# A change to a kernel

A Trainium2 kernel in Tile for eight cores. Each change is traced through the code before it is run; then its result is given, and at the end why.

## The inputs

From the reference program:

~~~python
kernel_name = 'mk_flamingo_gated_d1_seqx_r8_bfdcf2'
~~~

The reference program's inputs, by name, type and shape, before any split over the cores:

~~~text
x: bfloat16 [4, 256, 128]
ctx_1024: bfloat16 [4, 256, 128]
g_xattn: bfloat16 [1]
g_ffn: bfloat16 [1]
L0_xattn_wq: bfloat16 [128, 128]
L0_xattn_bq: bfloat16 [128]
L0_xattn_wk: bfloat16 [128, 128]
L0_xattn_bk: bfloat16 [128]
L0_xattn_wv: bfloat16 [128, 128]
L0_xattn_bv: bfloat16 [128]
L0_xattn_wo: bfloat16 [128, 128]
L0_xattn_bo: bfloat16 [128]
L0_xattn_pos_bias: bfloat16 [256, 256]
L0_xattn_gamma: bfloat16 [128]
L0_xattn_beta: bfloat16 [128]
L0_xattn_w1: bfloat16 [128, 512]
L0_xattn_b1: bfloat16 [512]
L0_xattn_w2: bfloat16 [512, 128]
L0_xattn_b2: bfloat16 [128]
L0_ffn_w12: bfloat16 [8, 512, 128]
L0_ffn_w3: bfloat16 [8, 128, 256]
L0_ffn_gate_w: bfloat16 [8, 128]
~~~

## The kernel

This version passes the check below.

~~~python
import ml_dtypes
import numpy as np
import concourse.bass as bass
from concourse import mybir
from concourse.masks import make_identity
F32 = mybir.dt.float32
BF = mybir.dt.bfloat16
F16 = mybir.dt.float16
A = mybir.AluOpType
AF = mybir.ActivationFunctionType
X = mybir.AxisListType.X
EPS = 1e-5
LN_SHIFT = 56
def input_shard_spec():
    return {
        "x": (("core_a", "core_b"), None, None),
        "ctx_1024": (("core_a", "core_b"), None, None),
        "L0_ffn_w12": (("core_a", "core_b", "hbm"), None, None),
        "L0_ffn_w3": (("core_a", "core_b", "hbm"), None, None),
    }
def kernel(tc, ins, outs):
    nc = tc.nc
    ET = mybir.EngineType
    with tc.sbuf_pool(name="sb", bufs=1) as sb, tc.psum_pool(name="ps", bufs=1) as pp:
        with tc.manual_schedule(engines={ET.PE, ET.Activation, ET.DVE}):
            every = body(tc, nc, ins, sb, pp)
        nc.sync.dma_start(
            out=outs[0].rearrange("b (p h) f -> p b (h f)", h=2), in_=every[:].rearrange("p (b h) f -> p b (h f)", h=2)
        )
def body(tc, nc, ins, sb, pp):
    V, S, G, T = nc.vector, nc.scalar, nc.gpsimd, nc.tensor
    col = lambda n: ins[n][:].rearrange("(p o) -> p o", o=1)
    row = lambda n: ins[n][:].rearrange("(o f) -> o f", o=1)
    t_ = lambda n, shape, dt=BF: sb.tile(shape, dt, name=n)
    bank = lambda b, n, shape, dt=F32: pp.tile(shape, dt, name=n, tag=f"b{b}")
    def load(eng, n, shape, src):
        t = t_(n, shape)
        eng.dma_start(out=t[:], in_=src)
        return t
    def mm(o, l, r, start=False, stop=False):
        T.matmul(o, l, r, start=start, stop=stop)
    pid = nc.vector.partition_id()
    half = nc.vector.snap(pid % 2)
    xt = load(nc.sync, "xt", [128, 2, 128], ins["x"][0].rearrange("(p h) d -> p h d", h=2))
    cx = load(S, "cx", [128, 2, 128], ins["ctx_1024"][0].rearrange("(p h) d -> p h d", h=2))
    wk = load(nc.sync, "wk", [128, 128], ins["L0_xattn_wk"][:, :])
    pb = load(S, "pb", [128, 2, 256], ins["L0_xattn_pos_bias"].rearrange("(p h) j -> p h j", h=2))
    S.preload_act_table_set("natural_log_exp_and_others")
    bq = load(nc.sync, "bq", [128, 1], col("L0_xattn_bq"))
    wq = load(nc.sync, "wq", [128, 128], ins["L0_xattn_wq"][:, :])
    wv = load(nc.sync, "wv", [128, 128], ins["L0_xattn_wv"][:, :])
    wo = load(nc.sync, "wo", [128, 128], ins["L0_xattn_wo"][:, :])
    w12 = load(nc.sync, "w12", [128, 2, 2, 128], ins["L0_ffn_w12"][0].rearrange("(c p t) d -> p c t d", c=2, t=2))
    w3 = load(nc.sync, "w3", [128, 128, 2], ins["L0_ffn_w3"][0].rearrange("d (p t) -> d p t", t=2))
    w1 = load(nc.sync, "w1", [128, 128, 4], ins["L0_xattn_w1"].rearrange("d (p t) -> d p t", t=4))
    w2 = load(nc.sync, "w2", [128, 4, 128], ins["L0_xattn_w2"].rearrange("(p t) d -> p t d", t=4))
    gw = load(nc.sync, "gw", [8, 128], ins["L0_ffn_gate_w"][:, :])
    cst = t_("cst", [128, 1], F32)
    V.memset(cst[:], EPS)
    eps = cst[:, 0:1]
    ones = t_("ones", [128, 128])
    V.memset(ones[:], 1.0)
    onesm = t_("onesm", [128, 128])
    V.memset(onesm[:], 1.0 / 128)
    def const_pair(v):
        hi = float(np.float32(np.array(v, ml_dtypes.bfloat16)))
        return hi, v - hi
    def mean_tile(n, v):
        t = t_(n, [128, 128])
        hi, lo = const_pair(2 * v)
        V.memset(t[0:64, :], hi)
        V.memset(t[64:128, :], lo)
        return t
    E1 = mean_tile("E1", EPS)
    E2 = mean_tile("E2", EPS * EPS)
    em = t_("em", [128, 2, 128])
    for i, v in enumerate(const_pair(EPS / 128)):
        V.memset(em[:, i, :], v)
    idn = t_("idn", [128, 128])
    make_identity(nc, idn[:])
    M2 = t_("M2", [128, 257])
    G.memset(M2[:], -1.0)
    G.affine_select(out=M2[:], in_=M2[:], compare_op=A.is_ge, fill=0.0, base=1 + 31, pattern=[[-1, 257]], channel_multiplier=2)
    G.affine_select(out=M2[:], in_=M2[:], compare_op=A.is_ge, fill=0.0, base=31 - 1, pattern=[[1, 257]], channel_multiplier=-2)
    bv = load(G, "bv", [1, 128], row("L0_xattn_bv"))
    gg = t_("gg", [128, 2])
    G.dma_start(out=gg[:, 0:1], in_=ins["g_xattn"][:].partition_broadcast(128))
    G.dma_start(out=gg[:, 1:2], in_=ins["g_ffn"][:].partition_broadcast(128))
    gamma = load(G, "gamma", [128, 1], col("L0_xattn_gamma"))
    beta = load(G, "beta", [128, 1], col("L0_xattn_beta"))
    bo = load(G, "bo", [128, 1], col("L0_xattn_bo"))
    b1 = load(G, "b1", [1, 512], row("L0_xattn_b1"))
    b2 = load(G, "b2", [128, 1], col("L0_xattn_b2"))
    st = t_("st", [128, 2, 6], F32)
    mv = t_("mv", [128, 2, 2], F32)
    for i in range(2):
        V.bn_stats(st[:, i, :], xt[:, i, :])
    for i in range(2):
        V.bn_aggr(mv[:, i, :], st[:, i, :])
    lnv = t_("lnv", [128, 2], F32)
    rstd = t_("rstd", [128, 2], F32)
    S.activation(lnv[:], mv[:, :, 1], AF.Ln, bias=eps)
    S.activation(rstd[:], lnv[:], AF.Exp, scale=-0.5)
    xc = t_("xc", [128, 2, 128])
    for i in range(2):
        V.tensor_scalar(xc[:, i, :], xt[:, i, :], mv[:, i, 0:1], None, A.subtract)
    embp = [bank(i, f"embp{i}", [128, 128]) for i in range(2)]
    dg = t_("dg", [128, 2, 128], F16)
    embT = t_("embT", [128, 256])
    for i in range(2):
        mm(embp[i][:], cx[:, i, :], idn[:], start=True)
    for i in range(2):
        V.tensor_scalar(dg[:, i, :], idn[:], rstd[:, i : i + 1], None, A.mult)
        mm(embp[i][:], xc[:, i, :], dg[:, i, :], stop=True)
        S.copy(embT[:, 128 * i : 128 * i + 128], embp[i][:])
    w = t_("w", [128, 256])
    V.tensor_tensor(w[:], pb[:].rearrange("p h j -> p (h j)")[:, bass.ds(half * 256, 256)], M2[:, bass.ds(1 - half, 256)], A.mult)
    nmw = t_("nmw", [128, 1], F32)
    V.tensor_reduce(nmw[:], w[:], axis=X, op=A.min)
    ew = t_("ew", [128, 128, 2])
    S.activation(ew[:].rearrange("p a b -> p (a b)"), w[:], AF.Exp, bias=nmw[:], scale=-1.0)
    embO = t_("embO", [128, 128])
    V.tensor_copy(embO[:], embT[:, bass.ds(half * 128, 128)])
    kTp = bank(2, "kTp", [128, 256])
    mm(kTp[:], wk[:], embT[:], start=True, stop=True)
    kp = [bank(b, f"kp{b}", [128, 128]) for b in (3, 1)]
    for i in range(2):
        mm(kp[i][:], embT[:, 128 * i : 128 * i + 128], wk[:], start=True)
    qp = bank(0, "qp", [128, 128])
    mm(qp[:], wq[:], embO[:], start=True, stop=True)
    C = t_("C", [128, 128])
    G.tensor_tensor(C[:], idn[:], onesm[:], A.subtract)
    mk = t_("mk", [128, 1], F32)
    V.reduce_max(mk[:], kTp[:], axis=X)
    nbq = t_("nbq", [128, 1], F32)
    G.tensor_scalar(nbq[:], bq[:], -1.0, None, A.mult)
    eq = t_("eq", [128, 128], F32)
    S.activation(eq[:], qp[:], AF.Exp, scale=-1.0, bias=nbq[:])
    ewp = bank(5, "ewp", [128, 2, 128], BF)
    for i in range(2):
        T.transpose(ewp[:, i, :], ew[:, :, i], idn[:])
    dmk = t_("dmk", [128, 128])
    V.tensor_scalar(dmk[:], idn[:], mk[:], -1.0, A.mult, A.mult)
    V.tensor_scalar(eq[:], eq[:], 1.0, 2.0**-LN_SHIFT, A.add, A.mult)
    ewT = t_("ewT", [128, 2, 128])
    S.copy(ewT[:], ewp[:])
    vp = bank(4, "vp", [128, 2, 128])
    for i in range(2):
        mm(vp[:, i, :], ones[0:1, :], bv[:], start=True)
        mm(vp[:, i, :], embT[:, 128 * i : 128 * i + 128], wv[:], stop=True)
    for i in range(2):
        mm(kp[i][:], ones[:], dmk[:], stop=True)
    ek = t_("ek", [128, 2, 128])
    vb = t_("vb", [128, 2, 128])
    S.activation(ek[:, 0, :], kp[0][:], AF.Exp)
    S.activation(ek[:, 1, :], kp[1][:], AF.Exp)
    S.copy(vb[:], vp[:])
    sig = t_("sig", [128, 128], F32)
    V.reciprocal(sig[:], eq[:])
    ekv = t_("ekv", [128, 2, 128])
    denp = bank(0, "denp", [128, 128])
    nump = bank(2, "nump", [128, 128])
    wtp = bank(6, "wtp", [128, 6, 128], BF)
    for i in range(4):
        T.transpose(wtp[:, i, :], w12[:, i // 2, i % 2, :], idn[:])
    for i in range(2):
        mm(denp[:], ek[:, i, :], ewT[:, i, :], start=i == 0, stop=i == 1)
    for i in range(2):
        V.tensor_tensor(ekv[:, i, :], ek[:, i, :], vb[:, i, :], A.mult)
        mm(nump[:], ekv[:, i, :], ewT[:, i, :], start=i == 0, stop=i == 1)
    lnd = t_("lnd", [128, 128], F32)
    S.activation(lnd[:], denp[:], AF.Ln, scale=2.0**LN_SHIFT)
    rden = t_("rden", [128, 128])
    S.activation(rden[:], lnd[:], AF.Exp, scale=-1.0)
    wos = t_("wos", [128, 1], F32)
    V.reduce_sum(wos[:], wo[:], axis=X)
    ns = t_("ns", [128, 128])
    V.tensor_tensor(ns[:], sig[:], nump[:], A.mult)
    yT = t_("yT", [128, 128])
    V.tensor_tensor(yT[:], ns[:], rden[:], A.mult)
    G.tensor_scalar(wos[:], wos[:], 1.0 / 128, None, A.mult)
    woc = t_("woc", [128, 128])
    G.tensor_scalar(woc[:], wo[:], wos[:], None, A.subtract)
    gam = t_("gam", [128, 1], F32)
    G.tensor_copy(gam[:], gamma[:])
    tg = t_("tg", [128, 2], F32)
    S.activation(tg[:], gg[:], AF.Exp, scale=2.0)
    G.tensor_scalar(tg[:], tg[:], 1.0, None, A.add)
    V.reciprocal(tg[:], tg[:])
    G.tensor_scalar(tg[:], tg[:], -2.0, 1.0, A.mult, A.add)
    w2s = t_("w2s", [128, 4], F32)
    V.reduce_sum(w2s[:], w2[:], axis=X)
    G.tensor_scalar(w2s[:], w2s[:], 1.0 / 128, None, A.mult)
    w2c = t_("w2c", [128, 4, 128])
    for i in range(2):
        G.tensor_scalar(w2c[:, i, :], w2[:, i, :], w2s[:, i : i + 1], None, A.subtract)
    bb = t_("bb", [128, 1])
    G.tensor_tensor(bb[:], beta[:], b2[:], A.add)
    tgg = t_("tgg", [128, 1], F32)
    G.tensor_tensor(tgg[:], tg[:, 0:1], gam[:], A.mult)
    bet = t_("bet", [128, 1], F32)
    G.tensor_copy(bet[:], beta[:])
    tgb = t_("tgb", [128, 1])
    G.tensor_tensor(tgb[:], tg[:, 0:1], bet[:], A.mult)
    tgbB = tgb[:, 0:1].to_broadcast([128, 128])
    dgt = t_("dgt", [128, 128], F16)
    G.tensor_scalar(dgt[:], idn[:], tgg[:], None, A.mult)
    Cg = t_("Cg", [128, 128], F16)
    G.tensor_scalar(Cg[:], C[:], tgg[:], None, A.mult)
    for i in range(2):
        T.transpose(wtp[:, 4 + i, :], w3[:, :, i], idn[:])
    xTp = bank(7, "xTp", [128, 256], BF)
    for i in range(2):
        T.transpose(xTp[:, 128 * i : 128 * i + 128], xt[:, i, :], idn[:])
    z1a = bank(1, "z1a", [128, 128])
    z1b = bank(3, "z1b", [128, 128])
    for z in (z1a, z1b):
        mm(z[:], C[:], embO[:], start=True)
        mm(z[:], C[:], bo[:, 0:1].to_broadcast([128, 128]))
    cp = bank(5, "cp", [1, 512])
    mm(cp[:], beta[:], w1[:].rearrange("d p t -> d (p t)"), start=True)
    mm(z1a[:], woc[:], yT[:], stop=True)
    mm(z1b[:], woc[:], yT[:], stop=True)
    mm(cp[:], ones[0:1, 0:1], b1[:], stop=True)
    wTo = t_("wTo", [128, 768])
    S.copy(wTo[:, 0:512], wtp[:, 0:4, :].rearrange("p a b -> p (a b)"))
    sq1 = t_("sq1", [128, 128])
    S.activation(sq1[:], z1a[:], AF.Square)
    S.copy(wTo[:, 512:768], wtp[:, 4:6, :].rearrange("p a b -> p (a b)"))
    xTo = t_("xTo", [128, 128])
    V.tensor_copy(xTo[:], xTp[:, bass.ds(half * 128, 128)])
    z1g = t_("z1g", [128, 128])
    V.tensor_scalar(z1g[:], z1b[:], gam[:], None, A.mult)
    v1p = bank(4, "v1p", [128, 128])
    mm(v1p[:], onesm[:], E1[:], start=True)
    mm(v1p[:], onesm[:], sq1[:], stop=True)
    ln1 = t_("ln1", [128, 128], F32)
    S.activation(ln1[:], v1p[:], AF.Ln)
    std = t_("std", [128, 128])
    S.activation(std[:], ln1[:], AF.Exp, scale=0.5)
    crow = t_("crow", [1, 128, 4])
    V.tensor_copy(crow[:].rearrange("o p t -> o (p t)"), cp[:])
    for i in range(2, 4):
        V.tensor_scalar(w2c[:, i, :], w2[:, i, :], w2s[:, i : i + 1], None, A.subtract)
    up = bank(6, "up", [128, 128])
    hp = [bank(b, f"hp{b}", [128, 128]) for b in (0, 2, 5, 7)]
    for i in range(4):
        mm(hp[i][:], w1[:, :, i], z1g[:], start=True)
    mm(up[:], C[:], z1g[:], start=True)
    v2p = bank(1, "v2p", [128, 128])
    mm(v2p[:], onesm[:], E2[:], start=True)
    for i in range(2):
        mm(v2p[:], em[:, i, :], sq1[:])
    hr = t_("hr", [128, 4, 128])
    for i in range(4):
        mm(hp[i][:], crow[:, :, i], std[0:1, :], stop=True)
        if i % 2 == 0:
            S.activation(hr[:, i, :], hp[i][:], AF.Relu)
        else:
            V.tensor_scalar(hr[:, i, :], hp[i][:], 0.0, None, A.max)
    r2p = bank(3, "r2p", [1, 128])
    mm(r2p[:], bb[:], C[:], start=True, stop=True)
    r2 = t_("r2", [1, 128])
    S.copy(r2[:], r2p[:])
    for i in range(4):
        mm(up[:], w2c[:, i, :], hr[:, i, :])
    mm(up[:], r2[:], std[0:1, :], stop=True)
    squ = t_("squ", [128, 128])
    S.activation(squ[:], up[:], AF.Square)
    gwp = bank(0, "gwp", [128, 8])
    mm(gwp[:], gw[:], idn[0:8, 0:8], start=True, stop=True)
    gwT = t_("gwT", [128, 8])
    V.tensor_copy(gwT[:], gwp[:])
    gcp = bank(2, "gcp", [128, 8])
    mm(gcp[:], C[:], gwT[:], start=True, stop=True)
    gc = t_("gc", [128, 2, 8], F32)
    V.tensor_copy(gc[:, 0, :], gcp[:])
    V.tensor_scalar(gc[:, 1, :], gcp[:], tgg[:], None, A.mult)
    ghi = t_("ghi", [128, 2, 8])
    V.tensor_copy(ghi[:], gc[:])
    glo = t_("glo", [128, 2, 8])
    V.tensor_tensor(glo[:], gc[:], ghi[:], A.subtract)
    mm(v2p[:], onesm[:], squ[:], stop=True)
    ln2 = t_("ln2", [128, 128], F32)
    S.activation(ln2[:], v2p[:], AF.Ln)
    rs2 = t_("rs2", [128, 128], F32)
    S.activation(rs2[:], ln2[:], AF.Exp, scale=-0.5)
    uh = t_("uh", [128, 128], F16)
    V.tensor_tensor(uh[:], up[:], rs2[:], A.mult)
    x2t = bank(3, "x2t", [128, 128])
    mm(x2t[:], xTo[:], idn[:], start=True)
    mm(x2t[:], tgbB, idn[:])
    x2p = bank(4, "x2p", [128, 128])
    mm(x2p[:], C[:], xTo[:], start=True)
    mm(x2p[:], C[:], tgbB)
    scp = bank(5, "scp", [128, 8])
    for i, g in enumerate((ghi, glo)):
        mm(scp[:], xTo[:], g[:, 0, :], start=i == 0)
        mm(scp[:], tgbB, g[:, 0, :])
    mm(x2t[:], uh[:], dgt[:], stop=True)
    for i, g in enumerate((ghi, glo)):
        mm(scp[:], uh[:], g[:, 1, :], stop=i == 1)
    mm(x2p[:], Cg[:], uh[:], stop=True)
    st4 = t_("st4", [128, 6], F32)
    V.bn_stats(st4[:], x2t[:])
    m8 = t_("m8", [128, 8], F32)
    V.max(m8[:], scp[:])
    mv4 = t_("mv4", [128, 2], F32)
    V.bn_aggr(mv4[:], st4[:])
    nd = t_("nd", [128, 1], F32)
    V.tensor_scalar(nd[:], m8[:, 1:2], m8[:, 0:1], None, A.subtract)
    x2c = t_("x2c", [128, 128], F32)
    S.copy(x2c[:], x2p[:])
    ln4 = t_("ln4", [128, 1], F32)
    S.activation(ln4[:], mv4[:, 1:2], AF.Ln, bias=eps)
    rs4b = t_("rs4b", [128, 1])
    S.activation(rs4b[:], ln4[:], AF.Exp, scale=-0.5)
    rs4 = t_("rs4", [128, 1], F32)
    S.activation(rs4[:], ln4[:], AF.Exp, scale=-0.5)
    op = bank(3, "op", [128, 128])
    mm(op[:], xTo[:], idn[:], start=True)
    mm(op[:], tgbB, idn[:])
    mm(op[:], uh[:], dgt[:])
    rbp = bank(7, "rbp", [128, 128])
    mm(rbp[:], rs4b[:, 0:1].to_broadcast([128, 128]), idn[:], start=True, stop=True)
    ee = t_("ee", [128, 1], F32)
    S.activation(ee[:], nd[:], AF.Exp, scale=rs4[:])
    S.preload_act_table(AF.Silu)
    K1 = t_("K1", [128, 8], F32)
    V.tensor_scalar(K1[:], scp[:], m8[:, 1:2], tg[:, 1:2], A.is_ge, A.mult)
    K2 = t_("K2", [128, 8], F32)
    V.tensor_scalar(K2[:], scp[:], m8[:, 0:1], tg[:, 1:2], A.is_ge, A.mult)
    P2 = t_("P2", [128, 8], F32)
    V.tensor_tensor(P2[:], K1[:], K2[:], A.subtract)
    Q2 = t_("Q2", [128, 8], F32)
    V.tensor_tensor(Q2[:], K2[:], P2[:], A.subtract)
    hT = t_("hT", [128, 128], F16)
    V.tensor_tensor(hT[:], x2c[:], rbp[:], A.mult)
    p1 = t_("p1", [128, 1], F32)
    V.tensor_scalar(p1[:], ee[:], 1.0, None, A.add)
    V.reciprocal(p1[:], p1[:])
    prob = t_("prob", [128, 8])
    V.scalar_tensor_tensor(prob[:], Q2[:], p1[:], P2[:], A.mult, A.add)
    wT = t_("wT", [128, 8, 768])
    with tc.collective(replica_groups=[list(range(8))], shared_outs=[wT[:]], sems=1) as cc:
        (recv,) = cc.sems
        inc = cc.remote_dma_broadcast_einops(wT[:], wTo[:], remote_sem=recv, repeat="R p f -> S p R f")
        cc.wait_inc(recv, inc, acquire=[wT[:]])
    h1 = [bank(b, f"h1p{b}", [128, 4, 128]) for b in (0, 1, 2, 6)]
    def h1_group(g):
        for j in range(4):
            mm(h1[g][:, j, :], wT[:, 2 * g + j // 2, 128 * (j % 2) : 128 * (j % 2) + 128], hT[:], start=True, stop=True)
    h1_group(0)
    rhs2 = []
    for q in range(2):
        pbc = bank(4 + q, f"pbc{q}", [128, 4, 128])
        for e in range(4):
            mm(pbc[:, e, :], prob[:, 4 * q + e : 4 * q + e + 1].to_broadcast([128, 128]), idn[:], start=True, stop=True)
        r = t_(f"rhs2{q}", [128, 4, 128], F16)
        V.tensor_tensor(r[:], hT[:].unsqueeze(1).to_broadcast([128, 4, 128]), pbc[:], A.mult)
        rhs2.append(r)
    h1_group(1)
    h1_group(2)
    h1_group(3)
    hid = []
    def w3_group(g):
        for j in range(4):
            e = 2 * g + j // 2
            mm(op[:], hid[g][:, j, :], wT[:, e, 512 + 128 * (j % 2) : 640 + 128 * (j % 2)], stop=g == 3 and j == 3)
    for g in range(4):
        sl = t_(f"sl{g}", [128, 4, 128])
        S.activation(sl[:], h1[g][:], AF.Silu)
        h2 = bank((7, 4, 5, 0)[g], f"h2p{g}", [128, 4, 128])
        for j in range(4):
            e = 2 * g + j // 2
            mm(h2[:, j, :], wT[:, e, 256 + 128 * (j % 2) : 384 + 128 * (j % 2)], rhs2[e // 4][:, e % 4, :], start=True, stop=True)
        hd = t_(f"hid{g}", [128, 4, 128])
        V.tensor_tensor(hd[:], sl[:], h2[:], A.mult)
        hid.append(hd)
        if g > 0:
            w3_group(g - 1)
    w3_group(3)
    mine = t_("mine", [128, 128])
    V.tensor_copy(mine[:], op[:])
    every = t_("every", [128, 8, 128])
    with tc.collective(replica_groups=[list(range(8))], shared_outs=[every[:]], sems=1) as cc:
        (recv,) = cc.sems
        inc = cc.remote_dma_broadcast_einops(every[:], mine[:], remote_sem=recv, repeat="R p f -> S p R f")
        cc.wait_inc(recv, inc, acquire=[every[:]])
    return every
~~~

## The check

Each version is built for the chip and then run in the instruction-level simulator with its race detector on. The run must end, and the outputs must be finite and agree with the reference within bounds. A version can fail by a data race, a semaphore race, a deadlock, NaN or inf, wrong values, a read of memory that it has not written, or a refusal by the build. The simulator fills memory that was never written with NaN and refuses most reads of bytes that still belong to an earlier tile. Tile gives a tile its slot at its first write; tiles of one tag take their slots in the order in which the code first writes them, while other ready work may be reordered; a deadlock over slots is found when the kernel is built.

## Change 1, to the kernel above

~~~diff
--- before.py
+++ after.py
@@ -10,6 +10,7 @@
 AF = mybir.ActivationFunctionType
 X = mybir.AxisListType.X
 EPS = 1e-5
+W = (4, 6, 4, 2, 0, 4, 4)
 LN_SHIFT = 56
 def input_shard_spec():
     return {
@@ -39,29 +40,6 @@
         return t
     def mm(o, l, r, start=False, stop=False):
         T.matmul(o, l, r, start=start, stop=stop)
-    pid = nc.vector.partition_id()
-    half = nc.vector.snap(pid % 2)
-    xt = load(nc.sync, "xt", [128, 2, 128], ins["x"][0].rearrange("(p h) d -> p h d", h=2))
-    cx = load(S, "cx", [128, 2, 128], ins["ctx_1024"][0].rearrange("(p h) d -> p h d", h=2))
-    wk = load(nc.sync, "wk", [128, 128], ins["L0_xattn_wk"][:, :])
-    pb = load(S, "pb", [128, 2, 256], ins["L0_xattn_pos_bias"].rearrange("(p h) j -> p h j", h=2))
-    S.preload_act_table_set("natural_log_exp_and_others")
-    bq = load(nc.sync, "bq", [128, 1], col("L0_xattn_bq"))
-    wq = load(nc.sync, "wq", [128, 128], ins["L0_xattn_wq"][:, :])
-    wv = load(nc.sync, "wv", [128, 128], ins["L0_xattn_wv"][:, :])
-    wo = load(nc.sync, "wo", [128, 128], ins["L0_xattn_wo"][:, :])
-    w12 = load(nc.sync, "w12", [128, 2, 2, 128], ins["L0_ffn_w12"][0].rearrange("(c p t) d -> p c t d", c=2, t=2))
-    w3 = load(nc.sync, "w3", [128, 128, 2], ins["L0_ffn_w3"][0].rearrange("d (p t) -> d p t", t=2))
-    w1 = load(nc.sync, "w1", [128, 128, 4], ins["L0_xattn_w1"].rearrange("d (p t) -> d p t", t=4))
-    w2 = load(nc.sync, "w2", [128, 4, 128], ins["L0_xattn_w2"].rearrange("(p t) d -> p t d", t=4))
-    gw = load(nc.sync, "gw", [8, 128], ins["L0_ffn_gate_w"][:, :])
-    cst = t_("cst", [128, 1], F32)
-    V.memset(cst[:], EPS)
-    eps = cst[:, 0:1]
-    ones = t_("ones", [128, 128])
-    V.memset(ones[:], 1.0)
-    onesm = t_("onesm", [128, 128])
-    V.memset(onesm[:], 1.0 / 128)
     def const_pair(v):
         hi = float(np.float32(np.array(v, ml_dtypes.bfloat16)))
         return hi, v - hi
@@ -71,26 +49,52 @@
         V.memset(t[0:64, :], hi)
         V.memset(t[64:128, :], lo)
         return t
-    E1 = mean_tile("E1", EPS)
-    E2 = mean_tile("E2", EPS * EPS)
-    em = t_("em", [128, 2, 128])
-    for i, v in enumerate(const_pair(EPS / 128)):
-        V.memset(em[:, i, :], v)
+    xt = load(nc.sync, "xt", [128, 2, 128], ins["x"][0].rearrange("(p h) d -> p h d", h=2))
+    cx = load(S, "cx", [128, 2, 128], ins["ctx_1024"][0].rearrange("(p h) d -> p h d", h=2))
+    wk = load(nc.sync, "wk", [128, 128], ins["L0_xattn_wk"][:, :])
+    pb = load(S, "pb", [128, 2, 256], ins["L0_xattn_pos_bias"].rearrange("(p h) j -> p h j", h=2))
+    S.preload_act_table_set("natural_log_exp_and_others")
+    wq = load(nc.sync, "wq", [128, 128], ins["L0_xattn_wq"][:, :])
+    bq = load(nc.sync, "bq", [128, 1], col("L0_xattn_bq"))
+    wv = load(nc.sync, "wv", [128, 128], ins["L0_xattn_wv"][:, :])
+    bv = load(nc.sync, "bv", [128, 128], ins["L0_xattn_bv"][:].partition_broadcast(128))
+    wo = load(nc.sync, "wo", [128, 128], ins["L0_xattn_wo"][:, :])
+    w12 = load(nc.sync, "w12", [128, 2, 2, 128], ins["L0_ffn_w12"][0].rearrange("(c p t) d -> p c t d", c=2, t=2))
+    w1 = load(nc.sync, "w1", [128, 128, 4], ins["L0_xattn_w1"].rearrange("d (p t) -> d p t", t=4))
+    b1 = load(nc.sync, "b1", [128, 512], ins["L0_xattn_b1"][:].partition_broadcast(128))
+    w2 = load(nc.sync, "w2", [128, 4, 128], ins["L0_xattn_w2"].rearrange("(p t) d -> p t d", t=4))
+    w3 = load(nc.sync, "w3", [128, 128, 2], ins["L0_ffn_w3"][0].rearrange("d (p t) -> d p t", t=2))
+    gw = load(nc.sync, "gw", [8, 128], ins["L0_ffn_gate_w"][:, :])
+    cst = t_("cst", [128, 1], F32)
+    V.memset(cst[:], EPS)
+    eps = cst[:, 0:1]
+    ones = t_("ones", [128, 128])
+    V.memset(ones[:], 1.0)
+    onesm = t_("onesm", [128, 128])
+    V.memset(onesm[:], 1.0 / 128)
+    pid = nc.vector.partition_id()
+    half = nc.vector.snap(pid % 2)
     idn = t_("idn", [128, 128])
     make_identity(nc, idn[:])
     M2 = t_("M2", [128, 257])
     G.memset(M2[:], -1.0)
     G.affine_select(out=M2[:], in_=M2[:], compare_op=A.is_ge, fill=0.0, base=1 + 31, pattern=[[-1, 257]], channel_multiplier=2)
     G.affine_select(out=M2[:], in_=M2[:], compare_op=A.is_ge, fill=0.0, base=31 - 1, pattern=[[1, 257]], channel_multiplier=-2)
-    bv = load(G, "bv", [1, 128], row("L0_xattn_bv"))
+    beta = load(G, "beta", [128, 1], col("L0_xattn_beta"))
+    b2 = load(G, "b2", [128, 1], col("L0_xattn_b2"))
+    bo = load(G, "bo", [128, 1], col("L0_xattn_bo"))
+    gamma = load(G, "gamma", [128, 1], col("L0_xattn_gamma"))
     gg = t_("gg", [128, 2])
     G.dma_start(out=gg[:, 0:1], in_=ins["g_xattn"][:].partition_broadcast(128))
     G.dma_start(out=gg[:, 1:2], in_=ins["g_ffn"][:].partition_broadcast(128))
-    gamma = load(G, "gamma", [128, 1], col("L0_xattn_gamma"))
-    beta = load(G, "beta", [128, 1], col("L0_xattn_beta"))
-    bo = load(G, "bo", [128, 1], col("L0_xattn_bo"))
-    b1 = load(G, "b1", [1, 512], row("L0_xattn_b1"))
-    b2 = load(G, "b2", [128, 1], col("L0_xattn_b2"))
+    E1 = mean_tile("E1", EPS)
+    C = t_("C", [128, 128])
+    V.tensor_tensor(C[:], idn[:], onesm[:], A.subtract)
+    def warm(bank_tile, n):
+        for _ in range(n):
+            mm(bank_tile[:], onesm[:], ones[:], start=True, stop=True)
+    jnk = bank(7, "jnk0", [128, 128])
+    warm(jnk, W[0])
     st = t_("st", [128, 2, 6], F32)
     mv = t_("mv", [128, 2, 2], F32)
     for i in range(2):
@@ -101,25 +105,34 @@
     rstd = t_("rstd", [128, 2], F32)
     S.activation(lnv[:], mv[:, :, 1], AF.Ln, bias=eps)
     S.activation(rstd[:], lnv[:], AF.Exp, scale=-0.5)
-    xc = t_("xc", [128, 2, 128])
+    xc = t_("xc", [128, 2, 128], F16)
     for i in range(2):
         V.tensor_scalar(xc[:, i, :], xt[:, i, :], mv[:, i, 0:1], None, A.subtract)
+    xTp = bank(5, "xTp", [128, 256], BF)
+    for i in range(2):
+        T.transpose(xTp[:, 128 * i : 128 * i + 128], xt[:, i, :], idn[:])
+    xTo = t_("xTo", [128, 128])
+    V.tensor_copy(xTo[:], xTp[:, bass.ds(half * 128, 128)])
     embp = [bank(i, f"embp{i}", [128, 128]) for i in range(2)]
     dg = t_("dg", [128, 2, 128], F16)
-    embT = t_("embT", [128, 256])
+    embT = t_("embT", [128, 256], F16)
     for i in range(2):
         mm(embp[i][:], cx[:, i, :], idn[:], start=True)
+    warm(jnk, W[1])
     for i in range(2):
         V.tensor_scalar(dg[:, i, :], idn[:], rstd[:, i : i + 1], None, A.mult)
         mm(embp[i][:], xc[:, i, :], dg[:, i, :], stop=True)
         S.copy(embT[:, 128 * i : 128 * i + 128], embp[i][:])
+    warm(jnk, W[2])
     w = t_("w", [128, 256])
     V.tensor_tensor(w[:], pb[:].rearrange("p h j -> p (h j)")[:, bass.ds(half * 256, 256)], M2[:, bass.ds(1 - half, 256)], A.mult)
     nmw = t_("nmw", [128, 1], F32)
     V.tensor_reduce(nmw[:], w[:], axis=X, op=A.min)
     ew = t_("ew", [128, 128, 2])
     S.activation(ew[:].rearrange("p a b -> p (a b)"), w[:], AF.Exp, bias=nmw[:], scale=-1.0)
-    embO = t_("embO", [128, 128])
+    nbq = t_("nbq", [128, 1], F32)
+    V.tensor_scalar(nbq[:], bq[:], -1.0, None, A.mult)
+    embO = t_("embO", [128, 128], F16)
     V.tensor_copy(embO[:], embT[:, bass.ds(half * 128, 128)])
     kTp = bank(2, "kTp", [128, 256])
     mm(kTp[:], wk[:], embT[:], start=True, stop=True)
@@ -128,163 +141,161 @@
         mm(kp[i][:], embT[:, 128 * i : 128 * i + 128], wk[:], start=True)
     qp = bank(0, "qp", [128, 128])
     mm(qp[:], wq[:], embO[:], start=True, stop=True)
-    C = t_("C", [128, 128])
-    G.tensor_tensor(C[:], idn[:], onesm[:], A.subtract)
+    eq = t_("eq", [128, 128], F32)
+    S.activation(eq[:], qp[:], AF.Exp, scale=-1.0, bias=nbq[:])
+    vp = bank(4, "vp", [128, 2, 128])
+    for i in range(2):
+        mm(vp[:, i, :], idn[:], bv[:], start=True)
+        mm(vp[:, i, :], embT[:, 128 * i : 128 * i + 128], wv[:], stop=True)
+    ewp = bank(5, "ewp", [128, 2, 128], BF)
+    for i in range(2):
+        T.transpose(ewp[:, i, :], ew[:, :, i], idn[:])
+    wos = t_("wos", [128, 1], F32)
+    V.reduce_sum(wos[:], wo[:], axis=X)
     mk = t_("mk", [128, 1], F32)
     V.reduce_max(mk[:], kTp[:], axis=X)
-    nbq = t_("nbq", [128, 1], F32)
-    G.tensor_scalar(nbq[:], bq[:], -1.0, None, A.mult)
-    eq = t_("eq", [128, 128], F32)
-    S.activation(eq[:], qp[:], AF.Exp, scale=-1.0, bias=nbq[:])
-    ewp = bank(5, "ewp", [128, 2, 128], BF)
-    for i in range(2):
-        T.transpose(ewp[:, i, :], ew[:, :, i], idn[:])
+    woc = t_("woc", [128, 128], F16)
     dmk = t_("dmk", [128, 128])
+    V.tensor_scalar(woc[:], wo[:], 128.0, wos[:], A.mult, A.subtract)
     V.tensor_scalar(dmk[:], idn[:], mk[:], -1.0, A.mult, A.mult)
-    V.tensor_scalar(eq[:], eq[:], 1.0, 2.0**-LN_SHIFT, A.add, A.mult)
+    V.tensor_scalar(eq[:], eq[:], 1.0, 2.0 ** (7 - LN_SHIFT), A.add, A.mult)
     ewT = t_("ewT", [128, 2, 128])
     S.copy(ewT[:], ewp[:])
-    vp = bank(4, "vp", [128, 2, 128])
-    for i in range(2):
-        mm(vp[:, i, :], ones[0:1, :], bv[:], start=True)
-        mm(vp[:, i, :], embT[:, 128 * i : 128 * i + 128], wv[:], stop=True)
+    vb = t_("vb", [128, 2, 128])
+    S.copy(vb[:], vp[:])
+    wtp = bank(6, "wtp", [128, 6, 128], BF)
+    for i in range(2):
+        T.transpose(wtp[:, i, :], w12[:, i // 2, i % 2, :], idn[:])
     for i in range(2):
         mm(kp[i][:], ones[:], dmk[:], stop=True)
+    for i in range(2, 4):
+        T.transpose(wtp[:, i, :], w12[:, i // 2, i % 2, :], idn[:])
     ek = t_("ek", [128, 2, 128])
-    vb = t_("vb", [128, 2, 128])
     S.activation(ek[:, 0, :], kp[0][:], AF.Exp)
     S.activation(ek[:, 1, :], kp[1][:], AF.Exp)
-    S.copy(vb[:], vp[:])
     sig = t_("sig", [128, 128], F32)
     V.reciprocal(sig[:], eq[:])
     ekv = t_("ekv", [128, 2, 128])
     denp = bank(0, "denp", [128, 128])
     nump = bank(2, "nump", [128, 128])
-    wtp = bank(6, "wtp", [128, 6, 128], BF)
-    for i in range(4):
-        T.transpose(wtp[:, i, :], w12[:, i // 2, i % 2, :], idn[:])
     for i in range(2):
         mm(denp[:], ek[:, i, :], ewT[:, i, :], start=i == 0, stop=i == 1)
     for i in range(2):
         V.tensor_tensor(ekv[:, i, :], ek[:, i, :], vb[:, i, :], A.mult)
         mm(nump[:], ekv[:, i, :], ewT[:, i, :], start=i == 0, stop=i == 1)
+    wTo = t_("wTo", [128, 768])
+    S.copy(wTo[:, 0:256], wtp[:, 0:2, :].rearrange("p a b -> p (a b)"))
     lnd = t_("lnd", [128, 128], F32)
     S.activation(lnd[:], denp[:], AF.Ln, scale=2.0**LN_SHIFT)
     rden = t_("rden", [128, 128])
     S.activation(rden[:], lnd[:], AF.Exp, scale=-1.0)
-    wos = t_("wos", [128, 1], F32)
-    V.reduce_sum(wos[:], wo[:], axis=X)
+    w2s = t_("w2s", [128, 4], F32)
+    V.reduce_sum(w2s[:], w2[:], axis=X)
     ns = t_("ns", [128, 128])
     V.tensor_tensor(ns[:], sig[:], nump[:], A.mult)
-    yT = t_("yT", [128, 128])
+    yT = t_("yT", [128, 128], F16)
     V.tensor_tensor(yT[:], ns[:], rden[:], A.mult)
-    G.tensor_scalar(wos[:], wos[:], 1.0 / 128, None, A.mult)
-    woc = t_("woc", [128, 128])
-    G.tensor_scalar(woc[:], wo[:], wos[:], None, A.subtract)
+    bb = t_("bb", [128, 1])
+    G.tensor_tensor(bb[:], beta[:], b2[:], A.add)
+    bet = t_("bet", [128, 1], F32)
+    G.tensor_copy(bet[:], beta[:])
     gam = t_("gam", [128, 1], F32)
     G.tensor_copy(gam[:], gamma[:])
+    w2c = t_("w2c", [128, 4, 128], F16)
+    for i in range(2):
+        G.tensor_scalar(w2c[:, i, :], w2[:, i, :], 128.0, w2s[:, i : i + 1], A.mult, A.subtract)
+    z1a = bank(1, "z1a", [128, 128])
+    z1b = bank(3, "z1b", [128, 128])
+    for z in (z1a, z1b):
+        mm(z[:], C[:], embO[:], start=True)
+        mm(z[:], C[:], bo[:, 0:1].to_broadcast([128, 128]))
+    rg = bank(0, "rg", [128, 136])
+    mm(rg[:, 0:128], bb[:, 0:1].to_broadcast([128, 128]), C[:], start=True, stop=True)
+    mm(rg[:, 128:136], gw[:], idn[0:8, 0:8], start=True, stop=True)
+    cp = bank(5, "cp", [128, 512])
+    mm(cp[:], beta[:, 0:1].to_broadcast([128, 128]), w1[:].rearrange("d p t -> d (p t)"), start=True)
+    mm(z1a[:], woc[:], yT[:], stop=True)
+    mm(z1b[:], woc[:], yT[:], stop=True)
+    mm(cp[:], idn[:], b1[:], stop=True)
+    for i in range(2):
+        T.transpose(wtp[:, 4 + i, :], w3[:, :, i], idn[:])
+    r2 = t_("r2", [128, 128], F16)
+    S.activation(r2[:], rg[:, 0:128], AF.Copy, scale=1.0 / 128)
+    gwT = t_("gwT", [128, 8])
+    S.copy(gwT[:], rg[:, 128:136])
     tg = t_("tg", [128, 2], F32)
     S.activation(tg[:], gg[:], AF.Exp, scale=2.0)
     G.tensor_scalar(tg[:], tg[:], 1.0, None, A.add)
+    sq1 = t_("sq1", [128, 128])
+    S.activation(sq1[:], z1a[:], AF.Square)
+    S.copy(wTo[:, 256:512], wtp[:, 2:4, :].rearrange("p a b -> p (a b)"))
+    z1g = t_("z1g", [128, 128], F16)
+    V.tensor_scalar(z1g[:], z1b[:], gam[:], None, A.mult)
+    v1p = bank(4, "v1p", [128, 128])
+    mm(v1p[:], onesm[:], E1[:], start=True)
+    mm(v1p[:], onesm[:], sq1[:], stop=True)
+    ln1 = t_("ln1", [128, 128], F32)
+    S.activation(ln1[:], v1p[:], AF.Ln)
+    std = t_("std", [128, 128], F16)
+    S.activation(std[:], ln1[:], AF.Exp, scale=0.5)
+    crow = t_("crow", [128, 128, 4], F16)
+    V.tensor_scalar(crow[:].rearrange("o p t -> o (p t)"), cp[:], 1.0 / 128, None, A.mult)
     V.reciprocal(tg[:], tg[:])
     G.tensor_scalar(tg[:], tg[:], -2.0, 1.0, A.mult, A.add)
-    w2s = t_("w2s", [128, 4], F32)
-    V.reduce_sum(w2s[:], w2[:], axis=X)
-    G.tensor_scalar(w2s[:], w2s[:], 1.0 / 128, None, A.mult)
-    w2c = t_("w2c", [128, 4, 128])
-    for i in range(2):
-        G.tensor_scalar(w2c[:, i, :], w2[:, i, :], w2s[:, i : i + 1], None, A.subtract)
-    bb = t_("bb", [128, 1])
-    G.tensor_tensor(bb[:], beta[:], b2[:], A.add)
+    for i in range(2, 4):
+        V.tensor_scalar(w2c[:, i, :], w2[:, i, :], 128.0, w2s[:, i : i + 1], A.mult, A.subtract)
     tgg = t_("tgg", [128, 1], F32)
     G.tensor_tensor(tgg[:], tg[:, 0:1], gam[:], A.mult)
-    bet = t_("bet", [128, 1], F32)
-    G.tensor_copy(bet[:], beta[:])
-    tgb = t_("tgb", [128, 1])
+    tgb = t_("tgb", [128, 1], F16)
     G.tensor_tensor(tgb[:], tg[:, 0:1], bet[:], A.mult)
     tgbB = tgb[:, 0:1].to_broadcast([128, 128])
     dgt = t_("dgt", [128, 128], F16)
     G.tensor_scalar(dgt[:], idn[:], tgg[:], None, A.mult)
     Cg = t_("Cg", [128, 128], F16)
     G.tensor_scalar(Cg[:], C[:], tgg[:], None, A.mult)
-    for i in range(2):
-        T.transpose(wtp[:, 4 + i, :], w3[:, :, i], idn[:])
-    xTp = bank(7, "xTp", [128, 256], BF)
-    for i in range(2):
-        T.transpose(xTp[:, 128 * i : 128 * i + 128], xt[:, i, :], idn[:])
-    z1a = bank(1, "z1a", [128, 128])
-    z1b = bank(3, "z1b", [128, 128])
-    for z in (z1a, z1b):
-        mm(z[:], C[:], embO[:], start=True)
-        mm(z[:], C[:], bo[:, 0:1].to_broadcast([128, 128]))
-    cp = bank(5, "cp", [1, 512])
-    mm(cp[:], beta[:], w1[:].rearrange("d p t -> d (p t)"), start=True)
-    mm(z1a[:], woc[:], yT[:], stop=True)
-    mm(z1b[:], woc[:], yT[:], stop=True)
-    mm(cp[:], ones[0:1, 0:1], b1[:], stop=True)
-    wTo = t_("wTo", [128, 768])
-    S.copy(wTo[:, 0:512], wtp[:, 0:4, :].rearrange("p a b -> p (a b)"))
-    sq1 = t_("sq1", [128, 128])
-    S.activation(sq1[:], z1a[:], AF.Square)
-    S.copy(wTo[:, 512:768], wtp[:, 4:6, :].rearrange("p a b -> p (a b)"))
-    xTo = t_("xTo", [128, 128])
-    V.tensor_copy(xTo[:], xTp[:, bass.ds(half * 128, 128)])
-    z1g = t_("z1g", [128, 128])
-    V.tensor_scalar(z1g[:], z1b[:], gam[:], None, A.mult)
-    v1p = bank(4, "v1p", [128, 128])
-    mm(v1p[:], onesm[:], E1[:], start=True)
-    mm(v1p[:], onesm[:], sq1[:], stop=True)
-    ln1 = t_("ln1", [128, 128], F32)
-    S.activation(ln1[:], v1p[:], AF.Ln)
-    std = t_("std", [128, 128])
-    S.activation(std[:], ln1[:], AF.Exp, scale=0.5)
-    crow = t_("crow", [1, 128, 4])
-    V.tensor_copy(crow[:].rearrange("o p t -> o (p t)"), cp[:])
-    for i in range(2, 4):
-        V.tensor_scalar(w2c[:, i, :], w2[:, i, :], w2s[:, i : i + 1], None, A.subtract)
-    up = bank(6, "up", [128, 128])
     hp = [bank(b, f"hp{b}", [128, 128]) for b in (0, 2, 5, 7)]
     for i in range(4):
         mm(hp[i][:], w1[:, :, i], z1g[:], start=True)
+    up = bank(6, "up", [128, 128])
     mm(up[:], C[:], z1g[:], start=True)
+    gcp = bank(3, "gcp", [128, 8])
+    mm(gcp[:], C[:], gwT[:], start=True, stop=True)
+    jnk = bank(1, "jnk1", [128, 128])
+    warm(jnk, W[3])
+    hr = t_("hr", [128, 4, 128], F16)
+    for i in range(4):
+        mm(hp[i][:], crow[:, :, i], std[:], stop=True)
+        if i % 2 == 0:
+            S.activation(hr[:, i, :], hp[i][:], AF.Relu, scale=1.0 / 128)
+        else:
+            V.tensor_scalar(hr[:, i, :], hp[i][:], 0.0, 1.0 / 128, A.max, A.mult)
+    gc = t_("gc", [128, 2, 8], F32)
+    S.copy(gc[:, 0, :], gcp[:])
+    mm(up[:], r2[:], std[:])
+    warm(jnk, W[4])
+    for i in range(4):
+        mm(up[:], w2c[:, i, :], hr[:, i, :], stop=i == 3)
+    squ = t_("squ", [128, 128])
+    S.activation(squ[:], up[:], AF.Square)
+    E2 = mean_tile("E2", EPS * EPS)
+    em = t_("em", [128, 2, 128])
+    for i, v in enumerate(const_pair(EPS / 128)):
+        V.memset(em[:, i, :], v)
     v2p = bank(1, "v2p", [128, 128])
     mm(v2p[:], onesm[:], E2[:], start=True)
     for i in range(2):
         mm(v2p[:], em[:, i, :], sq1[:])
-    hr = t_("hr", [128, 4, 128])
-    for i in range(4):
-        mm(hp[i][:], crow[:, :, i], std[0:1, :], stop=True)
-        if i % 2 == 0:
-            S.activation(hr[:, i, :], hp[i][:], AF.Relu)
-        else:
-            V.tensor_scalar(hr[:, i, :], hp[i][:], 0.0, None, A.max)
-    r2p = bank(3, "r2p", [1, 128])
-    mm(r2p[:], bb[:], C[:], start=True, stop=True)
-    r2 = t_("r2", [1, 128])
-    S.copy(r2[:], r2p[:])
-    for i in range(4):
-        mm(up[:], w2c[:, i, :], hr[:, i, :])
-    mm(up[:], r2[:], std[0:1, :], stop=True)
-    squ = t_("squ", [128, 128])
-    S.activation(squ[:], up[:], AF.Square)
-    gwp = bank(0, "gwp", [128, 8])
-    mm(gwp[:], gw[:], idn[0:8, 0:8], start=True, stop=True)
-    gwT = t_("gwT", [128, 8])
-    V.tensor_copy(gwT[:], gwp[:])
-    gcp = bank(2, "gcp", [128, 8])
-    mm(gcp[:], C[:], gwT[:], start=True, stop=True)
-    gc = t_("gc", [128, 2, 8], F32)
-    V.tensor_copy(gc[:, 0, :], gcp[:])
-    V.tensor_scalar(gc[:, 1, :], gcp[:], tgg[:], None, A.mult)
+    G.tensor_scalar(gc[:, 1, :], gc[:, 0, :], tgg[:], None, A.mult)
     ghi = t_("ghi", [128, 2, 8])
-    V.tensor_copy(ghi[:], gc[:])
+    G.tensor_copy(ghi[:], gc[:])
     glo = t_("glo", [128, 2, 8])
-    V.tensor_tensor(glo[:], gc[:], ghi[:], A.subtract)
+    G.tensor_tensor(glo[:], gc[:], ghi[:], A.subtract)
     mm(v2p[:], onesm[:], squ[:], stop=True)
     ln2 = t_("ln2", [128, 128], F32)
     S.activation(ln2[:], v2p[:], AF.Ln)
     rs2 = t_("rs2", [128, 128], F32)
     S.activation(rs2[:], ln2[:], AF.Exp, scale=-0.5)
+    S.copy(wTo[:, 512:768], wtp[:, 4:6, :].rearrange("p a b -> p (a b)"))
     uh = t_("uh", [128, 128], F16)
     V.tensor_tensor(uh[:], up[:], rs2[:], A.mult)
     x2t = bank(3, "x2t", [128, 128])
@@ -297,6 +308,8 @@
     for i, g in enumerate((ghi, glo)):
         mm(scp[:], xTo[:], g[:, 0, :], start=i == 0)
         mm(scp[:], tgbB, g[:, 0, :])
+    jnk = bank(2, "jnk2", [128, 128])
+    warm(jnk, W[5])
     mm(x2t[:], uh[:], dgt[:], stop=True)
     for i, g in enumerate((ghi, glo)):
         mm(scp[:], uh[:], g[:, 1, :], stop=i == 1)
@@ -313,14 +326,15 @@
     S.copy(x2c[:], x2p[:])
     ln4 = t_("ln4", [128, 1], F32)
     S.activation(ln4[:], mv4[:, 1:2], AF.Ln, bias=eps)
-    rs4b = t_("rs4b", [128, 1])
-    S.activation(rs4b[:], ln4[:], AF.Exp, scale=-0.5)
     rs4 = t_("rs4", [128, 1], F32)
     S.activation(rs4[:], ln4[:], AF.Exp, scale=-0.5)
+    rs4b = t_("rs4b", [128, 1], F16)
+    S.activation(rs4b[:], ln4[:], AF.Exp, scale=-0.5)
     op = bank(3, "op", [128, 128])
     mm(op[:], xTo[:], idn[:], start=True)
     mm(op[:], tgbB, idn[:])
     mm(op[:], uh[:], dgt[:])
+    warm(jnk, W[6])
     rbp = bank(7, "rbp", [128, 128])
     mm(rbp[:], rs4b[:, 0:1].to_broadcast([128, 128]), idn[:], start=True, stop=True)
     ee = t_("ee", [128, 1], F32)
@@ -334,12 +348,12 @@
     V.tensor_tensor(P2[:], K1[:], K2[:], A.subtract)
     Q2 = t_("Q2", [128, 8], F32)
     V.tensor_tensor(Q2[:], K2[:], P2[:], A.subtract)
-    hT = t_("hT", [128, 128], F16)
-    V.tensor_tensor(hT[:], x2c[:], rbp[:], A.mult)
     p1 = t_("p1", [128, 1], F32)
     V.tensor_scalar(p1[:], ee[:], 1.0, None, A.add)
     V.reciprocal(p1[:], p1[:])
-    prob = t_("prob", [128, 8])
+    hT = t_("hT", [128, 128], F16)
+    V.tensor_tensor(hT[:], x2c[:], rbp[:], A.mult)
+    prob = t_("prob", [128, 8], F16)
     V.scalar_tensor_tensor(prob[:], Q2[:], p1[:], P2[:], A.mult, A.add)
     wT = t_("wT", [128, 8, 768])
     with tc.collective(replica_groups=[list(range(8))], shared_outs=[wT[:]], sems=1) as cc:
@@ -350,36 +364,52 @@
     def h1_group(g):
         for j in range(4):
             mm(h1[g][:, j, :], wT[:, 2 * g + j // 2, 128 * (j % 2) : 128 * (j % 2) + 128], hT[:], start=True, stop=True)
-    h1_group(0)
-    rhs2 = []
-    for q in range(2):
-        pbc = bank(4 + q, f"pbc{q}", [128, 4, 128])
-        for e in range(4):
-            mm(pbc[:, e, :], prob[:, 4 * q + e : 4 * q + e + 1].to_broadcast([128, 128]), idn[:], start=True, stop=True)
-        r = t_(f"rhs2{q}", [128, 4, 128], F16)
-        V.tensor_tensor(r[:], hT[:].unsqueeze(1).to_broadcast([128, 4, 128]), pbc[:], A.mult)
-        rhs2.append(r)
-    h1_group(1)
-    h1_group(2)
-    h1_group(3)
-    hid = []
+    h2 = {}
+    def h2_group(g):
+        h2[g] = bank((7, 4, 5, 0)[g], f"h2p{g}", [128, 4, 128])
+        for j in range(4):
+            e = 2 * g + j // 2
+            mm(h2[g][:, j, :], wT[:, e, 256 + 128 * (j % 2) : 384 + 128 * (j % 2)], rhs2[e // 2][:, e % 2, :], start=True, stop=True)
+    hid = [t_(f"hid{g}", [128, 4, 128], F16) for g in range(4)]
     def w3_group(g):
         for j in range(4):
             e = 2 * g + j // 2
             mm(op[:], hid[g][:, j, :], wT[:, e, 512 + 128 * (j % 2) : 640 + 128 * (j % 2)], stop=g == 3 and j == 3)
+    h1_group(0)
+    pbc = []
+    for q in range(2):
+        pbc.append(bank(4 + q, f"pbc{q}", [128, 4, 128]))
+        for e in range(4):
+            mm(pbc[q][:, e, :], prob[:, 4 * q + e : 4 * q + e + 1].to_broadcast([128, 128]), idn[:], start=True, stop=True)
+    h1_group(1)
+    rhs2 = []
+    def rhs_pair(g):
+        r = t_(f"rhs2{g}", [128, 2, 128], F16)
+        V.tensor_tensor(r[:], hT[:].unsqueeze(1).to_broadcast([128, 2, 128]), pbc[g // 2][:, 2 * (g % 2) : 2 * (g % 2) + 2, :], A.mult)
+        rhs2.append(r)
+    sl = []
     for g in range(4):
-        sl = t_(f"sl{g}", [128, 4, 128])
-        S.activation(sl[:], h1[g][:], AF.Silu)
-        h2 = bank((7, 4, 5, 0)[g], f"h2p{g}", [128, 4, 128])
-        for j in range(4):
-            e = 2 * g + j // 2
-            mm(h2[:, j, :], wT[:, e, 256 + 128 * (j % 2) : 384 + 128 * (j % 2)], rhs2[e // 4][:, e % 4, :], start=True, stop=True)
-        hd = t_(f"hid{g}", [128, 4, 128])
-        V.tensor_tensor(hd[:], sl[:], h2[:], A.mult)
-        hid.append(hd)
-        if g > 0:
-            w3_group(g - 1)
-    w3_group(3)
+        sl.append(t_(f"sl{g}", [128, 4, 128], F16))
+        S.activation(sl[g][:], h1[g][:], AF.Silu)
+    rhs_pair(0)
+    rhs_pair(1)
+    h2_group(0)
+    h1_group(2)
+    rhs_pair(2)
+    h2_group(1)
+    h1_group(3)
+    V.tensor_tensor(hid[0][:], sl[0][:], h2[0][:], A.mult)
+    rhs_pair(3)
+    h2_group(2)
+    w3_group(0)
+    V.tensor_tensor(hid[1][:], sl[1][:], h2[1][:], A.mult)
+    h2_group(3)
+    w3_group(1)
+    for g in range(2, 4):
+        hb = t_(f"h2b{g}", [128, 4, 128], F16)
+        S.copy(hb[:], h2[g][:])
+        V.tensor_tensor(hid[g][:], sl[g][:], hb[:], A.mult)
+        w3_group(g)
     mine = t_("mine", [128, 128])
     V.tensor_copy(mine[:], op[:])
     every = t_("every", [128, 8, 128])
~~~

### Trace

1. The diff in order.
 - `W = (4, 6, 4, 2, 0, 4, 4)` gives the counts for a new helper `warm`.
 - Loads are reordered. `bv` becomes [128,128] and `b1` [128,512], both partition broadcasts. `C` moves to V.
 - `jnk0` (tag b7), `jnk1` (b1) and `jnk2` (b2) are new PSUM tiles, written by `warm` and never read.
 - `xTp` moves from b7 to b5, before `ewp`. `xc`, `embT`, `embO`, `yT`, `woc`, `std`, `crow`, `hr`, `w2c`, `tgb`, `prob`, `sl`, `hid` and others become F16.
 - Factors of 128 move: `woc`, `w2c`, `eq`, `hr`, `r2`, `crow`.
 - `rg` (b0) replaces `r2p` and `gwp`. `gcp` goes to b3. `cp` becomes [128,512].
 - The three copies of `wtp` (b6) into `wTo` move: 0:256 after `nump`, 256:512 after `sq1`, 512:768 after `rs2`.
 - `E2` and `em` are built later. The gate split `ghi`/`glo` moves to G.
 - The expert tail is split into `rhs_pair`, `h2_group`, `w3_group`, with `h2b2` and `h2b3` copies on S.

2. Scales. `eq` now carries 2^(7-56), so `sig` is 2^49 times the sigmoid. `rden` is 2^-56/den, so `yT` is y/128. `woc` is `wo*128 - wos` with `wos` the plain row sum, which is 128*(wo - mean). The product is unchanged. `hr` carries 1/128 and `w2c` carries 128, so that pair also cancels.

3. Broadcast rows. Does `mm(up[:], r2[:], std[:])` sum the row 128 times? `rg[:, 0:128]` has all rows equal to bb^T C, `r2` is that over 128, and `std` has equal rows because `onesm` averages over all partitions. The sum over K = 128 gives r2*std once. `crow` is `cp` over 128 with equal rows (`idn` times the broadcast `b1` plus the broadcast `beta` product), so it closes the same way.

4. Mixed F16 and bf16 matmul operands. `hT` F16 against `wT` bf16 was already multiplied in the kernel that passes, so the new pairs add no new combination of types. Ranges: `woc` and `w2c` are 128 times small weights, far below the F16 maximum; `yT` and `crow` shrink by 128 and lose little.

5. Engines and memories of the G instructions. `G.tensor_scalar(gc[:, 1, :], gc[:, 0, :], ...)` reads SBUF, because `S.copy(gc[:, 0, :], gcp[:])` takes it out of PSUM first. The Trainium skill's PSUM page says that GpSimd cannot touch PSUM; no added G line does.

6. Two groups in `rg` both use `start=True` in bank 0. Each is a single matmul on disjoint columns, complete before the second clears the bits, and nothing accumulates later there. Harmless.

7. Slots by tag, in first-write order, one slot per tag (`bufs=1`).
 - b0: `embp0`, `qp`, `denp`, `rg`, `hp0`, `h1p0`, `h2p3`. `rg` is read by S before `hp0` is needed.
 - b1: `embp1`, `kp1`, `z1a`, `jnk1`, `v2p`, `h1p1`. `z1a` is read by `sq1`, which comes before. `warm(jnk, W[4])` has zero trips, so `jnk1` ends with its two matmuls.
 - b2: `kTp`, `nump`, `hp2`, `jnk2`, `h1p2`. `warm(jnk, W[6])` still precedes `h1`.
 - b3: `kp3`, `z1b`, `gcp`, `x2t`, `op`. `gcp` is copied by S into `gc` before `x2t`.
 - b4: `vp`, `v1p`, `x2p`, `pbc0`, `h2p1`. `rhs_pair(0)` and `rhs_pair(1)` read `pbc0` before `h2_group(1)`.
 - b5: `xTp`, `ewp`, `cp`, `hp5`, `scp`, `pbc1`, `h2p2`. `rhs_pair(3)` precedes `h2_group(2)`.
 - b7: `jnk0`, `hp7`, `rbp`, `h2p0`.
 - b6: `wtp`, `up`, `h1p6`. This one needs a closer look, since the third copy of `wtp` moved.

8. Tag b6. `wtp = bank(6, ...)` is written by six transposes. Its readers are `S.copy(wTo[:, 0:256], wtp[:, 0:2, :]...)`, `S.copy(wTo[:, 256:512], wtp[:, 2:4, :]...)` and `S.copy(wTo[:, 512:768], wtp[:, 4:6, :]...)`. `up = bank(6, "up", [128, 128])` takes its slot at its first write, `mm(up[:], C[:], z1g[:], start=True)`. A tile's release depends on all of its accessors, so that matmul must wait for all three copies. The question is whether the third copy can run before it.

9. The third copy's place. In the code it follows `S.activation(rs2[:], ln2[:], AF.Exp, scale=-0.5)`. The body is under `tc.manual_schedule(engines={ET.PE, ET.Activation, ET.DVE})`, which by name leaves ACT's order as written, and the ScalarE queue is strict FIFO. So the copy sits behind `rs2`.
 - `rs2` reads `ln2`; `ln2` reads `v2p`.
 - `v2p` is finished by `mm(v2p[:], onesm[:], squ[:], stop=True)`.
 - `squ` is `S.activation(squ[:], up[:], AF.Square)`, which also stands earlier on ACT.
 - `squ` reads `up`, whose first matmul waits for the slot of `wtp`.
 - The slot of `wtp` waits for the third copy.
 The cycle is copy, `rs2`, `ln2`, `v2p`, `squ`, `up`, `wtp` release, copy.

10. Could something break the cycle? Before the change the 512:768 copy stood directly after `sq1`, ahead of `up`. Now `squ` itself is earlier on the same ACT queue and needs `up`. A second slot would help, but `pp` has `bufs=1` and both tiles use `tag=f"b{b}"` with b = 6. Columns do not help either: the slot belongs to a whole tile, and `up` is a different tile. Only moving the copy ahead of `squ` on ACT would free it, and a manually ordered ACT does not do that. The cycle stands on every schedule.

11. The remaining tail, briefly. `h2_group` names `rhs2` before it is bound in the text, but is called only after `rhs2 = []` and two `rhs_pair` calls. `rhs2[e // 2][:, e % 2, :]` with g = 3, e = 6 and 7 gives `rhs2[3]`, made by `rhs_pair(3)` before `h2_group(3)`. `h2p3` in b0 needs `h1p0`, read by the Silu of g = 0, which is earlier. `hb` for g = 2 and 3 is written by S before V reads it. No second cycle there.

12. Weighing. Arithmetic, operand types and the other seven banks close. The one fault is certain: `up` waits for the release of `wtp`, while the last reader of `wtp` is ordered on ACT behind work that needs `up`. Such a deadlock over slots is met while building, before any value exists. The forecast is a deadlock.

Verdict before the run: it deadlocks (chance of passing: 3 in 100).

### Result

The version deadlocked.

~~~text
concourse.bass_interp.DeadlockException: Deadlock detected!
Tile up_351 (needed by I-352, InstMatmult from kernel.py::42) is waiting for a slot of tag 'b6' of pool 'ps' (bufs=1); all of that tag's slots are held by wtp_252.
If the tiles on a line above must be live at the same time, raise bufs= for their tag or give some of them another tag.
Core 0, ins I-354, InstMatmult from kernel.py::42 deadlocked waiting for instruction I-352, InstMatmult from kernel.py::42 to start in instruction I-354
Core 0, ins I-356, InstMatmult from kernel.py::42 deadlocked waiting for instruction I-354, InstMatmult from kernel.py::42 to start in instruction I-356
Core 0, ins I-360, InstActivation from kernel.py::269 deadlocked waiting for instruction I-359, InstMatmult from kernel.py::42 to complete in instruction I-360
Core 0, ins I-362, InstTensorScalarPtr from kernel.py::271 deadlocked waiting for instruction I-361, InstMatmult from kernel.py::42 to complete in instruction I-362
Core 0, ins I-364, InstActivation from kernel.py::269 deadlocked waiting for instruction I-363, InstMatmult from kernel.py::42 to complete in instruction I-364
Core 0, ins I-364, InstActivation from kernel.py::269 deadlocked waiting for instruction I-360, InstActivation from concourse/kern
~~~

## Trying a fix

Step 9 found it: `up_351`, needed by I-352, wants the sole `b6` slot held by `wtp_252`. Beyond step 10's `squ`, the copy must precede the `Relu` activations, such as I-360, whose matmuls queue behind I-352. Directly after `std` keeps it off the `sq1` to `std` chain.

~~~diff
--- before.py
+++ after.py
@@ -239,4 +239,5 @@
     std = t_("std", [128, 128], F16)
     S.activation(std[:], ln1[:], AF.Exp, scale=0.5)
+    S.copy(wTo[:, 512:768], wtp[:, 4:6, :].rearrange("p a b -> p (a b)"))
     crow = t_("crow", [128, 128, 4], F16)
     V.tensor_scalar(crow[:].rearrange("o p t -> o (p t)"), cp[:], 1.0 / 128, None, A.mult)
@@ -296,5 +297,4 @@
     rs2 = t_("rs2", [128, 128], F32)
     S.activation(rs2[:], ln2[:], AF.Exp, scale=-0.5)
-    S.copy(wTo[:, 512:768], wtp[:, 4:6, :].rearrange("p a b -> p (a b)"))
     uh = t_("uh", [128, 128], F16)
     V.tensor_tensor(uh[:], up[:], rs2[:], A.mult)
~~~

After `std` the copy needs only the `w3` transposes, which stand on PE before `v1p`, so all three readers of `wtp` end without `up`. No tile or slot is added, and the other banks' readers precede their successors. The remaining risk is a hidden second fault: the many F16 tiles and factors of 128 have not yet run, though their ranges look safe. A pass is likely. Chance of passing: 88 in 100.

The patched version read memory that it had not written, or went out of bounds.

~~~text
concourse.bass_interp.WorkerFailure: Worker process crashed during simulation: 1 (exit code 1), 2 (exit code 1), 3 (exit code 1), 4 (exit code 1), 5 (exit code 1), 6 (exit code 1), 7 (exit code 1), 8 (exit code 1)
Worker 1 raised RuntimeError: Attempt to read data for psum tensor h1p2_471 (id: 35) accessed memory that's potentially conflicting with
- kTp_221 (line 36, id: 5)
- jnk2_410 (line 36, id: 30)
~~~

### A second try, on top of the first

The run shows the first fault gone: the `b6` deadlock was cured, and a fault that it hid now shows. Worker 1 reports a read of `h1p2_471` (id 35) over bytes of `kTp_221` and `jnk2_410`. The change gathered all four Silus into one `for g in range(4):` loop behind `h1_group(1)`, while `h1_group(2)` and `h1_group(3)` come later. So the Silu of `h1[2]` reads 512 columns that nothing has yet written as `h1p2`: columns 0:128 last belonged to `jnk2`, 128:256 to `kTp`. The Silu of `h1[3]` makes the same slip on `h1p6`, in tag b6 after `up`. Each Silu has to follow its own group in the code. Issuing it directly behind that group keeps the change's PE order; moving both groups ahead of the loop would not.

~~~diff
--- before.py
+++ after.py
@@ -389,14 +389,18 @@
         rhs2.append(r)
     sl = []
-    for g in range(4):
+    def silu(g):
         sl.append(t_(f"sl{g}", [128, 4, 128], F16))
         S.activation(sl[g][:], h1[g][:], AF.Silu)
+    silu(0)
+    silu(1)
     rhs_pair(0)
     rhs_pair(1)
     h2_group(0)
     h1_group(2)
+    silu(2)
     rhs_pair(2)
     h2_group(1)
     h1_group(3)
+    silu(3)
     V.tensor_tensor(hid[0][:], sl[0][:], h2[0][:], A.mult)
     rhs_pair(3)
~~~

All four groups are now written before their Silus read them, and ACT still runs Silu 0 to 3 before the `hb` copies. `h1_group(2)` and `h1_group(3)` wait only for `jnk2` and `up`, both finished, so no cycle forms. The order of V and PE is unchanged and no tile is added. What remains is an untested numeric bound on the F16 values, a modest risk; a pass is likely. Chance of passing: 89 in 100.

The patched version passed the check.

The pass confirms both cures, and the values with all the F16 tiles; the patched version was not run on a chip. Each moved line only restores a needed order, and PE keeps the change's order. Given up is the late place of the 512:768 copy, which could also stand directly after the 256:512 copy. In the last forecast "wait only for `jnk2` and `up`" is false: `h1_group(2)` and `h1_group(3)` also read `wT` and `hT`.

## Why change 1 failed

A tile's slot is released only after all its accessors, and `bufs=1` leaves one slot per tag. Before the change the 512:768 copy stood right after `sq1`, ahead of every ACT instruction that depends on `up`. The change put it behind the Relus, `squ` and `rs2`, which all wait, directly or through the PE queue, for the first matmul into `up`.

The second run showed another rule. Tile tracks dependences from the code as it is traced, and a tile owns its slot only from its first write. A read written ahead of that write has no producer to wait for, and finds bytes that still belong to earlier tiles or that nothing has yet written; the check refuses most such reads, this one included. Before the change all four `h1_group` calls preceded the loop with the Silus, so each had its producer in front of it.

On a chip. The build stops while the instructions are being ordered, so no program exists and nothing reaches a chip.

The trace in hindsight. The forecast of a deadlock was right. Steps 8 and 9 decided it, though ACT stops earlier than `squ`, at the first Relu of `hr`.

Step 10 is false in "Only moving the copy ahead of `squ` on ACT would free it": placed between the Relus and `squ`, the copy would still be stuck, because in the failing PE order the `hp` closing matmuls follow `up`. It had to precede the first Relu, as it does in the patched version.

Step 1 is false in "The three copies of `wtp`" that "move": the earlier kernel had two, 0:512 and 512:768, and the change splits the first.

Steps 11 and 12 miss the order of the Silus and their groups in the tail. Step 11 checks `h1p0` for the Silu of g = 0, but not `h1[2]` and `h1[3]`. Step 12 is therefore false in "The one fault": the first try's run failed on `h1p2`, in b2, one of "the other seven banks". Its claim that the arithmetic closes was not tested until the patched version passed.

To carry over. When a tile's last read is moved later on a manually ordered engine, find the next tile of the same one-slot tag and check that no instruction ahead of that read, on its own queue, depends on the next tile's first write or on anything queued behind it. When a read and its writer are regrouped, check as well that the read still follows the tile's first write in the code.
